# A change to a kernel

A Trainium2 kernel in raw Bass. Each change is traced through the code before it is run; then its result is given, and at the end why.

## The inputs

From the reference program:

~~~python
kernel_name = 'mk_perceiver_d1_seqx_r2_a6c956'
~~~

The reference program's inputs, by name, type and shape:

~~~text
x: float32 [8, 64, 512]
ctx_1024: float32 [8, 1601, 512]
L0_xattn_Wq: float32 [512, 512]
L0_xattn_bq: float32 [512]
L0_xattn_Wk: float32 [512, 512]
L0_xattn_bk: float32 [512]
L0_xattn_Wv: float32 [512, 512]
L0_xattn_bv: float32 [512]
L0_xattn_ln_gamma: float32 [512]
L0_xattn_ln_beta: float32 [512]
L0_attn_q_weight: float32 [512, 16, 32]
L0_attn_v_weight: float32 [512, 16, 32]
L0_attn_out_w: float32 [512, 512]
L0_attn_out_b: float32 [512]
L0_ffn_w_q: float32 [512, 512]
L0_ffn_w_k: float32 [512, 512]
L0_ffn_w_gate: float32 [512, 64]
L0_ffn_value_experts: float32 [8, 8, 512, 64]
L0_ffn_output_experts: float32 [8, 8, 64, 512]
~~~

## The kernel

This version passes the check below. Parts that the changes do not touch are left out, as marked.

~~~python
from contextlib import ExitStack
from math import sqrt
import concourse.bass as bass
from concourse import mybir
F32 = mybir.dt.float32
F32R = mybir.dt.float32r
BF16 = mybir.dt.bfloat16
ALU = mybir.AluOpType
ACT = mybir.ActivationFunctionType
AX_X = mybir.AxisListType.X
P = 128
MASKED = -1e30
LN_EPS = 1e-5
def perceiver_block(nc, a, out):
    B, S, D = a["x"].shape
    T = a["ctx_1024"].shape[1]
    N = B * S
    KC = D // P
    NT = N // P
# ... lines 20 to 24 left out
    D1 = D // H1
# ... lines 26 to 28 left out
    NG = S // 16
    INV1 = 1.0 / sqrt(D1)
# ... lines 31 to 33 left out
    assert (N, D, KC, NT, CH, NG) == (512, 512, 4, 4, 3, 4) and 0 < REM < P
    with ExitStack() as ctx:
# ... lines 36 to 43 left out
        xn = sb("xn", [P, NT, D])
        qT = sb("qT", [P, KC, N])
# ... lines 46 to 59 left out
        headmask = sb("headmask", [P, P])
        samepos = sb("samepos", [P, 8])
        apart = sb("apart", [P, 8], BF16)
        sqb = sb("sqb", [P, KC, NG, 4])
        rowrec = sb("rowrec", [P, KC, 4 * NG])
        causal = sb("causal", [P, 4 * P], BF16)
        neghalf = sb("neghalf", [P, S])
        cb = sb("cb", [P, KC, P])
# ... lines 68 to 94 left out
        vv = sxf[:, 0:NG * H1 * (D1 + 1)].rearrange("p (g h d) -> p g h d", g=NG, h=H1)
        vals = sxf[:, 0:NT * D].rearrange("p (i h e) -> p i h e", i=NT, h=H2)
        gmT = sxf[0:H2 * NE, 3136:3136 + N]
        oT = xn
        gate_rep = [wk, g32]
        o_buf = [mb, qT]
# ... lines 101 to 109 left out
        ps = ctx.enter_context(nc.psum_tensor("ps", [P, 8, 512], F32))
        acc, mir = ps[:, 0:3, :], ps[:, 3:6, :]
        bank = [ps[:, n, :] for n in range(8)]
        ld_x, ld_qv, ld_wq, ld_wv, ld_wk, ld_par = (sem(s) for s in ("ld_x", "ld_qv", "ld_wq", "ld_wv", "ld_wk", "ld_par"))
        ld_ctx = [sem(f"ld_ctx{c}") for c in range(CH + 1)]
        ld_first = sem("ld_first")
        first_hi, first_lo = sem("first_hi"), sem("first_lo")
        ld_bk, ld_bv, ld_wv2, ld_wg = (sem(s) for s in ("ld_bk", "ld_bv", "ld_wv2", "ld_wg"))
        ld_w = [sem("ld_w0"), sem("ld_w1")]
        consts, bfconst = sem("consts"), sem("bfconst")
        c_mm, c_done, ld_bq = sem("c_mm"), sem("c_done"), sem("ld_bq")
        s_stats, s_aggr, s_var, s_rstd, s_norm = (
            [sem(f"{s}{n}") for n in range(4)] for s in ("s_stats", "s_aggr", "s_var", "s_rstd", "s_norm"))
        xT_mm, xT_hi, xT_lo = sem("xT_mm"), sem("xT_hi"), sem("xT_lo")
        w_hi, w_lo = sem("w_hi"), sem("w_lo")
        q_mm, q_done = sem("q_mm"), sem("q_done")
        ctx_hi, ctx_lo, ctx_sum, sum_out = (sem(s) for s in ("ctx_hi", "ctx_lo", "ctx_sum", "sum_out"))
        gram_mm, cr_act, cr_dve, g_up, mir_mm, g_add, gt_mm, gh_done, gl_done = (
            sem(s) for s in ("gram_mm", "cr_act", "cr_dve", "g_up", "mir_mm", "g_add", "gt_mm", "gh_done", "gl_done"))
        m_mm, m_done, kv_mm, kv_done = (sem(s) for s in ("m_mm", "m_done", "kv_mm", "kv_done"))
        half_ones, s_mm, srow_done, sT_mm, s_done, r_mm, pick_done = (
            sem(s) for s in ("half_ones", "s_mm", "srow_done", "sT_mm", "s_done", "r_mm", "pick_done"))
        bk_near, rk_near, rv_sum, right_near, rb_done, r2_mm, r2_done = (
            sem(s) for s in ("bk_near", "rk_near", "rv_sum", "right_near", "rb_done", "r2_mm", "r2_done"))
        att_mm, y_done, xb_done, z_done, x1_done, ob_done = (
            sem(s) for s in ("att_mm", "y_done", "xb_done", "z_done", "x1_done", "ob_done"))
        qq_done, vv_mm, vv_done, samepos_done = (sem(s) for s in ("qq_done", "vv_mm", "vv_done", "samepos_done"))
        d_mm, d_add, d_exp, sqb_mm, sqb_done, d_rec, nv_mm, nv_done, vv_ones = (
            sem(s) for s in ("d_mm", "d_add", "d_exp", "sqb_mm", "sqb_done", "d_rec", "nv_mm", "nv_done", "vv_ones"))
        lg_mm, mx_done, nm_done, e_done, eT_mm, eT_done = (
            sem(s) for s in ("lg_mm", "mx_done", "nm_done", "e_done", "eT_mm", "eT_done"))
        pT_mm, pT_hi, pT_lo, op_mm, x2_done = (sem(s) for s in ("pT_mm", "pT_hi", "pT_lo", "op_mm", "x2_done"))
        k_done, wg_hi_done, wg_lo_done, gl_mm, gT_done, gl2_mm, ge_done, g_step, gm_done = (
            sem(s) for s in ("k_done", "wg_hi_done", "wg_lo_done", "gl_mm", "gT_done", "gl2_mm", "ge_done", "g_step", "gm_done"))
        gmT_mm, gmT_done, gm_stored = (sem(s) for s in ("gmT_mm", "gmT_done", "gm_stored"))
        ld_rep = [sem("ld_rep0"), sem("ld_rep1")]
        v_zero, v_mm, v_gated, v_added = (sem(s) for s in ("v_zero", "v_mm", "v_gated", "v_added"))
        e_rec, e_scaled, num_mm, oT_done = (sem(s) for s in ("e_rec", "e_scaled", "num_mm", "oT_done"))
        o_mul, o_hi, o_lo, out_mm, fin, st_out = (sem(s) for s in ("o_mul", "o_hi", "o_lo", "out_mm", "fin", "st_out"))
        block = ctx.enter_context(nc.Block())
        W_Q1, W_OUT, W_Q2, W_K2, W_VE, W_OE = 0, 1, 2, 3, 4, 4 + NE
        w_fixed = [a["qw"], a["owT"], a["wq2"], a["wk2"]]
        def blocks(w):
            return w.rearrange("(k p) n -> p k n", p=P)
        def half(h):
            return slice(4 * h, 4 * h + 4)
        def parts(e):
            return NT * (e + 1) if e < 2 else 2 * NT + e - 1
        def of_tile(i):
            return slice(i * P, (i + 1) * P)
        def num_tile(i):
            return bank[i][:, :].rearrange("p (k n) -> p k n", n=P)
        def chunk(c):
            return (slice(ROWS * c, ROWS * c + ROWS), P) if c < CH else (slice(CH * ROWS, CH * ROWS + 1), REM)
        def upper(t, bank_step):
            return t[:, 0:3 * bank_step].rearrange("p (m n) -> p m n", m=3)[:, :, 0:3 * P]
        def last_block(t):
            return t[:, 15 * P:16 * P]
        def lower(t):
            return t[:, P:16 * P].rearrange("p (m n) -> p m n", m=3)[:, :, 2 * P:4 * P]
        def xT_bank(n, k):
            return (6 + k % 2, (1, 2, 4, 5)[k], k)[n]
        def pair_base(n, h):
            return KC * (2 * n - 1) + KC * h
        def q2_bank(c):
            return bank[(7, 6, 4, 5)[c]]
# ... lines 176 to 182 stand in the diff
            return t[D1 * j:D1 * j + D1, D1 * c:D1 * c + D1]
        def by_head_of(t):
            return t.rearrange("p (c j d) -> p c j d", j=4, d=D1)
        def spread_heads(t):
            return t[:, 0:P].rearrange("p (c d) -> p c d", d=D1).unsqueeze(2).broadcast_to([P, KC, 4, D1])
        near_heads = headmask[:, :].rearrange("p (j d) -> p j d", d=D1).unsqueeze(1).broadcast_to([P, KC, 4, D1])
        def right_of(b):
            return raw[0:64, 4 + b, :] if b < B - 1 else psum_tmp[0:64, :]
        def rank2_bank(b):
            return bank[(1, 2, 0, 4, 1, 2, 4)[b]]
        def by_tile(t):
            return t.rearrange("p (c j d) -> p c j d", j=4, d=D1)
        def near4(rows):
            return hm4[rows, :].unsqueeze(1).unsqueeze(3).broadcast_to([rows.stop - rows.start, KC, 4, D1])
        def pair(n):
            return slice(2 * P * n, 2 * P * n + 2 * P)
        def near_heads_of(c):
            return kv[:, 2 * c:2 * c + 2, :].rearrange("p k n -> p (k n)")
        def near_bank(j):
            return (1, 2, 4, 5)[j]
        def num_bank(c, g):
            return ((0, 3), (6, 7), (1, 2), (4, 5))[c][g // 2]
        def num_heads(c):
            pairs = ps[:, 0:4:3, :] if c == 0 else ps[:, num_bank(c, 0):num_bank(c, 0) + 2, :]
            return pairs[:, :, 0:8 * (D1 + 1)].rearrange("p k (h d) -> p k h d", d=D1 + 1)
        def turn_bank(c):
            return bank[(0, 3, 1, 2)[c]]
        def natural(t):
            return t.rearrange("p (t s q) -> p s t q", t=B, q=8)
        def grouped(t):
            return t.rearrange("p (s t q) -> p s t q", t=B, q=8)
        def out_bank(i):
            return bank[(7, 6, 4, 5)[i]]
        def three(pe, dst, wh, wl, xh, xl, first, last):
            pe.matmul(dst, wh, xh, start=first, stop=False)
            pe.matmul(dst, wh, xl, start=False, stop=False)
            return pe.matmul(dst, wl, xh, start=False, stop=last)
        @block.sync
        def _(sp):
            def load_ctx(b, c):
                r, k = chunk(c)
                if c < CH:
                    src = a["ctx_1024"][b, c * P * ROWS:(c + 1) * P * ROWS, :].rearrange("(p r) d -> p r d", r=ROWS)
                else:
                    src = a["ctx_1024"][b, CH * P * ROWS:T, :].rearrange("p (r d) -> p r d", r=1)
                sp.dma_start(raw[0:k, r, :], src).then_inc(ld_ctx[c], 16)
            for t in (0, 2):
                sp.dma_start(raw[:, t:t + 2, :], a["ctx_1024"][0, 0:P * ROWS, :].rearrange("(p r) d -> p r d", r=ROWS)[:, t:t + 2, :]
                             ).then_inc(ld_ctx[0] if t else ld_first, 16)
            load_ctx(0, 1)
            sp.dma_start(xres[:, :, :], a["x"].rearrange("b s d -> (b s) d").rearrange("(i p) d -> p i d", p=P)).then_inc(ld_x, 16)
            load_ctx(0, 2)
            load_ctx(0, 3)
            sp.dma_start(mb[:, :, :], blocks(a["WqT"])).then_inc(ld_wq, 16)
            sp.dma_start(kv[:, 0:4, :], blocks(a["qw"])).then_inc(ld_qv, 16)
            sp.dma_start(kv[:, 4:8, :], blocks(a["vw"])).then_inc(ld_qv, 16)
            sp.dma_start(wv_raw, blocks(a["WvT"])).then_inc(ld_wv, 16)
            sp.dma_start(bq[:, :], a["bq"].rearrange("(k p) -> p k", p=P), allow_slow_non_contiguous=True).then_inc(ld_bq, 16)
            def next_ctx(b, c):
                sp.wait_ge(ctx_sum, b * NADD + (SUMMED[c] - NADD))
                load_ctx(b, c)
            next_ctx(1, 0)
            next_ctx(1, 1)
# ... lines 246 to 298 left out
        def _(pool):
            pool.memset(ident[:, :], 0.0).then_inc(consts, 1)
            pool.memset(identb[:, :], 0.0).then_inc(consts, 1)
            pool.memset(headmask[:, :], 1.0).then_inc(consts, 1)
# ... lines 303 to 316 left out
            hm = headmask[:, :].rearrange("p (h d) -> p h d", d=D1)
            pool.affine_select(out=hm, in_=hm, compare_op=ALU.is_ge, fill=0.0, base=0,
                               pattern=[[-D1, 4], [0, D1]], channel_multiplier=1).then_inc(consts, 1)
            pool.wait_ge(consts, 10 + NE)
            pool.affine_select(out=hm, in_=hm, compare_op=ALU.is_ge, fill=0.0, base=D1 - 1,
                               pattern=[[D1, 4], [0, D1]], channel_multiplier=-1).then_inc(consts, 1)
# ... lines 323 to 391 left out
        def _(act):
            def xT_high(n, ks=range(KC)):
                for k in ks:
                    act.wait_ge(xT_mm, KC * (n + n // 2) + k + 1)
                    act.activation(gh[:, k, :], bank[xT_bank(n, k)][:, :], ACT.Copy).then_inc(xT_hi, 1)
            def ctx_high(b, c, first):
# ... lines 398 to 401 left out
                act.activation(hi[0:k, r, :], raw[0:k, r, :], ACT.Copy).then_inc(ctx_hi, 1)
            def first_high(c, t):
# ... lines 404 to 408 left out
                act.activation(hi[:, r, :], raw[:, r, :], ACT.Copy).then_inc(first_hi if t < ROWS - 1 else ctx_hi, 1)
            def cross_rows(b):
# ... lines 411 to 413 left out
                for m in range(2):
                    act.activation(cross[:, m, :], bank[3 + m][:, :], ACT.Copy).then_inc(cr_act, 1)
                if isinstance(b, int) and b == B - 1:
                    act.wait_ge(s_mm, 1)
                    act.activation(srow, bank[7][:, :], ACT.Copy).then_inc(srow_done, 1)
# ... lines 419 to 422 left out
            def upper_copy():
                act.activation(upper(g32f, 5 * P), acc[:, :, 0:3 * P], ACT.Copy).then_inc(g_up, 1)
                act.activation(last_block(g32f), acc[:, 2, 3 * P:4 * P], ACT.Copy).then_inc(g_up, 1)
            def gh_high(b):
# ... lines 427 to 430 left out
                act.activation(lower(ghf), mir[:, 0:2, :].rearrange("p m n -> p (m n)")[:, 0:6 * P].rearrange("p (m n) -> p m n", m=3),
                               ACT.Copy).then_inc(gh_done, 1)
                act.activation(upper(ghf, 5 * P), upper(g32f, 5 * P), ACT.Copy).then_inc(gh_done, 1)
                act.activation(last_block(ghf), last_block(g32f), ACT.Copy).then_inc(gh_done, 1)
            def m_copy(b, ms=range(KC)):
                for m in ms:
                    act.wait_ge(m_mm, b * 4 + m + 1)
                    act.activation(mb[:, m, :], bank[6 + m % 2][:, :], ACT.Copy).then_inc(m_done, 1)
# ... lines 439 to 442 left out
            act.wait_ge(ld_wq, 16)
            act.activation(wvh[:, :, :], mb[:, :, :], ACT.Copy).then_inc(w_hi, 1)
            xT_high(0, (0, 1))
            act.wait_ge(gram_mm, 4)
            for m in range(2):
                act.activation(cross[:, m, :], bank[3 + m][:, :], ACT.Copy).then_inc(cr_act, 1)
            xT_high(0, (2, 3))
            upper_copy()
            ctx_high(1, 0, False)
            act.wait_ge(gt_mm, 1)
            act.activation(lower(g32f), mir[:, 0:2, :].rearrange("p m n -> p (m n)")[:, 0:6 * P].rearrange("p (m n) -> p m n", m=3),
                           ACT.Copy).then_inc(gh_done, 1)
            ctx_high(1, 1, False)
            ctx_high(1, 2, False)
            act.wait_ge(ld_wv, 16)
            act.wait_ge(q_mm, KC)
            act.activation(wvh[:, :, :], wv_raw, ACT.Copy).then_inc(w_hi, 1)
            act.wait_ge(gh_done, 1)
            act.wait_ge(g_add, 5)
            act.activation(gh[:, :, :], g32[:, :, :], ACT.Copy).then_inc(gh_done, 2)
            ctx_high(1, 3, False)
            cross_rows(1)
            ctx_high(2, 0, False)
            m_copy(0)
            gh_high(1)
            with act.Fori(2, B - 1) as b:
                for c in range(1, 4):
                    ctx_high(b, c, False)
                cross_rows(b)
                ctx_high(b + 1, 0, False)
                m_copy(b - 1)
                gh_high(b)
            for c in range(1, 4):
                ctx_high(B - 1, c, False)
            cross_rows(B - 1)
            def w_high(n, slot, count):
                act.wait_ge(ld_w[slot], 16 * count)
                act.activation(hi[:, half(slot), :], raw[:, half(slot), :], ACT.Copy).then_inc(w_hi, 1)
            m_copy(B - 2, (0,))
            act.wait_ge(sT_mm, 1)
            act.activation(scol[:, :, :].rearrange("p k (b r) -> p k b r", r=4),
                           bank[7][:, :].rearrange("p (k b r) -> p k b r", k=KC, b=B)[:, :, :, 0:4], ACT.Copy).then_inc(s_done, 1)
            m_copy(B - 2, (1,))
            w_high(W_Q1, 0, 1)
            m_copy(B - 2, (2,))
            def right_part(b):
                act.wait_ge(right_near, 1)
                act.activation(right_of(b), right, ACT.Copy, scale=batch_of[:, b:b + 1]).then_inc(rb_done, 1)
            for b in range(4):
                right_part(b)
            m_copy(B - 2, (3,))
            gh_high(B - 1)
            for b in range(4, B):
                right_part(b)
            m_copy(B - 1)
            def xT_pair_high(n, h):
                for k in range(KC):
                    act.wait_ge(xT_mm, pair_base(n, h) + k + 1)
                    act.activation(gh[:, k, pair(h)], bank[xT_bank(n, k)][:, pair(h)], ACT.Copy).then_inc(xT_hi, 1)
            xT_pair_high(1, 0)
            xT_pair_high(1, 1)
            w_high(W_OUT, 1, 1)
            for k in range(KC):
# ... lines 506 to 514 stand in the diff
            def values_out(g):
                act.wait_ge(vv_mm, g + 1)
                act.activation(vv[:, g, :, 0:D1], vv_bank(g)[:, :].rearrange("p (h d) -> p h d", d=D1), ACT.Copy,
                               scale=INV1).then_inc(vv_done, 1)
# ... lines 519 to 525 stand in the diff
            nearness(2)
            nearness(3)
            near_high(0)
            near_high(1)
            w_high(W_Q2, 0, 2)
            near_high(2)
            near_high(3)
            def exps(u):
                act.wait_ge(nm_done, u + 1)
                if u >= 2:
                    act.wait_ge(eT_mm, u - 1)
                for s in range(4):
                    act.activation(ering[:, u % 2, s * P:(s + 1) * P], bank[u % 2][:, s * P:(s + 1) * P], ACT.Exp,
                                   bias=negmax[:, u % 2, s:s + 1], scale=1.0, accum_out=esum[:, u % 2, s:s + 1]).then_inc(e_done, 1)
            act.wait_ge(ld_wg, 16)
            act.wait_ge(wg_hi_done, 1)
            act.activation(wg_hi, wg_raw, ACT.Copy).then_inc(wg_hi_done, 1)
            xT_pair_high(2, 0)
            act.wait_ge(op_mm, NT)
            w_high(W_K2, 1, 2)
            xT_pair_high(2, 1)
            for k in range(KC):
                act.wait_ge(q_mm, 2 * KC + k + 1)
                act.activation(qT[:, k, :], q2_bank(k)[:, :], ACT.Copy, scale=SCALE2).then_inc(q_done, 1)
            w_high(W_VE, 0, 3)
            act.wait_ge(gl_mm, 1)
            act.activation(gateT[0:H2 * NE, :], bank[0][0:H2 * NE, :], ACT.Copy).then_inc(gT_done, 1)
            act.wait_ge(gl2_mm, 1)
            act.activation(gates, bank[1][:, 0:NT * H2 * NE], ACT.Exp, scale=-1.0).then_inc(ge_done, 1)
            act.wait_ge(q_mm, 4 * KC)
            w_high(W_VE + 1, 1, 3)
            def expert_high(w, used):
                act.wait_ge(ld_w[w % 2], 16 * (3 + w // 2))
                act.wait_ge(used[0], used[1])
                act.activation(hi[:, half(w % 2), :], raw[:, half(w % 2), :], ACT.Copy).then_inc(w_hi, 1)
            for e in range(NE):
                if e:
                    expert_high(e + 1, (v_mm, e * NT))
                if e < 4:
                    exps(2 * e)
                    exps(2 * e + 1)
                if e == 0:
                    act.wait_ge(gmT_mm, 1)
                    act.activation(gmT, bank[2][0:H2 * NE, :], ACT.Copy).then_inc(gmT_done, 1)
            def o_high(e, i):
                act.wait_ge(o_mul, NT * e + i + 1)
                act.activation((wvh, gh)[e][:, :, of_tile(i)], o_buf[e][:, :, of_tile(i)], ACT.Copy).then_inc(o_hi, 1)
            o_high(0, 0)
            o_high(0, 1)
            o_high(0, 2)
            expert_high(NE + 1, (v_mm, NE * NT))
            o_high(0, 3)
            for i in range(NT):
                o_high(1, i)
            for e in range(2, NE):
                expert_high(NE + e, (out_mm, e - 1))
                act.wait_ge(o_mul, parts(e))
                act.activation((wvh, gh)[e % 2][:, :, :], o_buf[e % 2][:, :, :], ACT.Copy).then_inc(o_hi, 1)
        @block.tensor
        def _(pe):
            def value_query_products():
                pe.wait_ge(ld_qv, 32)
                pe.wait_ge(g_up, 2)
                for c in range(KC):
                    for k in range(KC):
                        for j in range(4):
                            cols = slice(c * P + D1 * j, c * P + D1 * j + D1)
                            mm = pe.matmul(head_block(bank[0], c, j), kv[:, k, cols], kv[:, 4 + k, cols], start=(k == 0), stop=(k == KC - 1))
                mm.then_inc(c_mm, 1)
            def transposes_2(h):
                if h:
                    pe.wait_ge(xT_lo, pair_base(2, h))
                for i in (2 * h, 2 * h + 1):
                    pe.wait_ge(s_norm[3], i + 1)
                    for k in range(KC):
                        mm = pe.transpose(bank[xT_bank(2, k)][:, i * P:(i + 1) * P], xn[:, i, k * P:(k + 1) * P], ident[:, :])
                        if i % 2:
                            mm.then_inc(xT_mm, 1)
            def first_transposes(part):
# ... lines 605 to 608 left out
                for k in (2 * part, 2 * part + 1):
                    for i in range(NT):
                        pe.wait_ge(s_norm[0], i + 1)
                        mm = pe.transpose(bank[xT_bank(0, k)][:, i * P:(i + 1) * P], xn[:, i, k * P:(k + 1) * P], ident[:, :])
                    mm.then_inc(xT_mm, 1)
            def first_queries(cs):
                for c in cs:
                    if c == 0:
                        pe.wait_ge(w_lo, 1)
                    if c >= 2:
                        pe.wait_ge(q_done, c - 1)
# ... lines 620 to 679 left out
            def g_transposes(b):
                pe.wait_ge(g_add, b * 5 + 5)
                for n, (row, col) in enumerate(((3, 0), (0, 1), (0, 2), (1, 2), (1, 3), (2, 3))):
                    mm = pe.transpose(mir[:, n // 4, (n % 4) * P:(n % 4 + 1) * P], g32[:, row, col * P:(col + 1) * P], ident[:, :])
                mm.then_inc(gt_mm, 1)
            def m_part(b, m, first):
                if first and m == 0:
                    pe.wait_ge(w_lo, 2)
                    pe.wait_ge(q_done, KC)
# ... lines 689 to 700 left out
            def kv_part(b):
# ... lines 702 to 705 left out
                for c in range(KC):
                    for k in range(KC):
                        for j in range(4):
                            cols = slice(c * P + D1 * j, c * P + D1 * j + D1)
                            mm = pe.matmul(head_block(bank[6], c, j), wk[:, k, cols], mb[:, k, cols],
                                           start=(k == 0 and not (last and c)), stop=(k == KC - 1 and not last), skip_group_check=last)
                if last:
                    for c in range(KC):
                        for j in range(4):
                            cols = slice(c * P + D1 * j, c * P + D1 * j + D1)
# ... lines 716 to 752 left out
                for k in range(KC):
                    mm = pe.transpose(bank[7][:, k * P:(k + 1) * P], srow[:, k * P:(k + 1) * P], ident[:, :])
                mm.then_inc(sT_mm, 1)
            def sum_rows():
                pe.wait_ge(g_up, 2 * B)
                pe.wait_ge(s_done, 1)
                pe.wait_ge(ld_wv2, 16)
                for k in range(KC):
                    pe.matmul(bank[0][32:64, :], scol[:, k, :], wk[:, k, :], start=(k == 0), stop=(k == KC - 1))
                    mm = pe.matmul(bank[0][0:32, :], scol[:, k, :], wv_again[:, k, :], start=(k == 0), stop=(k == KC - 1))
                mm.then_inc(r_mm, 1)
            def rank2(b):
                if b == 0:
                    pe.wait_ge(bk_near, 1)
                    pe.wait_ge(rk_near, 1)
                pe.wait_ge(rb_done, b + 1)
                if b == 2:
                    pe.wait_ge(right_near, 1)
                if b == 3:
                    pe.wait_ge(gl_done, 3 * B - 2)
                if b >= 4:
                    pe.wait_ge(r2_done, (1, 2, 4)[b - 4])
                for c in range(KC):
                    cols = slice(c * P, (c + 1) * P)
                    mm = pe.matmul(rank2_bank(b)[:, cols], left[:, cols], right_of(b)[:, cols], start=True, stop=True)
                mm.then_inc(r2_mm, 1)
            def attend(i):
                if i == 0:
                    pe.wait_ge(mir_mm, B)
                    pe.wait_ge(g_add, 5 * B)
                if i == 1:
                    pe.wait_ge(rk_near, 1)
                    pe.wait_ge(right_near, 1)
                pe.wait_ge(r2_done, min(2 * i + 2, B - 1))
                if i == NT - 1:
                    pe.wait_ge(kv_done, B)
                for c in range(KC):
                    for b in (2 * i, 2 * i + 1):
                        cols = slice(c * P, (c + 1) * P)
                        p0 = S * (b % 2)
                        mm = pe.matmul(att_bank(i)[p0:p0 + S, cols], qT[:, c, b * S:(b + 1) * S], kv[:, b, cols],
                                       start=True, stop=True)
                mm.then_inc(att_mm, 1)
            row_sums()
            m_part(B - 2, 0, False)
            turn_sums()
            mirror(B - 1)
            pe.wait_ge(s_done, 1)
            m_part(B - 2, 1, False)
            sum_rows()
            m_part(B - 2, 2, False)
            m_part(B - 2, 3, False)
            g_transposes(B - 1)
            kv_part(B - 2)
            for b in range(4):
                rank2(b)
            attend(0)
            attend(1)
            for b in range(4, B - 1):
                rank2(b)
            attend(2)
            def transposes_1(i):
                pe.wait_ge(s_norm[2], i + 1)
                for k in range(KC):
# ... lines 817 to 824 stand in the diff
                        if c == 0:
                            pe.wait_ge(xT_lo, KC + KC * n + k + 1)
                        cols = slice(c * P, (c + 1) * P)
                        mm = three(pe, q1_bank(c)[:, pair(n)], hi[:, k, cols], lo[:, k, cols], gh[:, k, pair(n)], gl[:, k, pair(n)],
                                   k == 0, k == KC - 1)
                    if n:
                        mm.then_inc(q_mm, 1)
            for m in range(KC):
                m_part(B - 1, m, False)
            pe.wait_ge(r2_done, B - 1)
            transposes_1(0)
            transposes_1(1)
            kv_part(B - 1)
            pe.wait_ge(xT_lo, 2 * KC)
# ... lines 839 to 847 stand in the diff
                else:
                    pe.wait_ge(d_add, 4)
                for j in range(4):
                    pe.matmul(bank[near_bank(j)][:, :], identb[:, :], apart[:, :].unsqueeze(1).broadcast_to([P, S, 8]),
                              start=True, stop=False, skip_group_check=True)
                pe.wait_ge(qq_done, 2 * p + 2)
                for cg in range(2):
                    for j in range(4):
                        row = slice(D1 * j, D1 * j + D1)
                        other = xn[row, 2 * p:2 * p + 2, :].rearrange("p c (g s n) -> p (c g) s n", s=2, n=S)[:, :, cg, :]
                        pe.matmul(ps[S * cg:S * cg + S, near_bank(j), :], neghalf[row, :], other, start=False, stop=False,
                                  skip_group_check=True)
                pe.wait_ge(q_done, KC + 2 * p + 2)
                for c in range(2):
                    for g in range(NG):
                        for cg in range(2):
                            tok = slice(g * P + S * cg, g * P + S * cg + S)
                            for j in range(4):
                                row = slice(D1 * j, D1 * j + D1)
                                dst = ps[S * cg:S * cg + S, near_bank(j), c * 2 * P + g * S:c * 2 * P + g * S + S]
# ... lines 868 to 888 stand in the diff
                    pe.wait_ge(vv_ones, 1)
                    pe.wait_ge(vv_done, NG)
                if c == 2:
                    pe.wait_ge(d_add, 8)
                for g in range(NG):
                    for j in range(4):
                        for cg in range(2):
                            row = slice(S * cg, S * cg + S)
                            col = (g % 2) * 4 + j
                            mm = pe.matmul(bank[num_bank(c, g)][row, col * (D1 + 1):(col + 1) * (D1 + 1)],
                                           near_heads_of(c)[row, j * 2 * P + g * S:j * 2 * P + g * S + S],
                                           vv[row, g, 4 * c + j, :], start=True, stop=True, skip_group_check=True)
                mm.then_inc(nv_mm, 1)
            def turn_values(c):
                pe.wait_ge(nv_done, c + 1)
                for g in range(NG):
                    tok = slice(g * P, (g + 1) * P)
# ... lines 906 to 913 stand in the diff
            turn_values(0)
            turn_values(1)
            def transpose_e(u):
                pe.wait_ge(e_scaled, u + 1)
                if u < 2:
                    pe.wait_ge(gmT_done, 1)
                else:
                    pe.wait_ge(eT_done, u - 1)
                for s in range(4):
                    mm = pe.transpose(bank[2 + u % 2][:, s * P:(s + 1) * P], ering[:, u % 2, s * P:(s + 1) * P], ident[:, :])
                mm.then_inc(eT_mm, 1)
            def out_part(i, ks):
                for k in ks:
                    pe.wait_ge(pT_lo, k + 1)
                    rows = slice(i * P, (i + 1) * P)
                    mm = three(pe, out_bank(i)[:, :], wvh[:, k, rows], wvl[:, k, rows], hi[:, 4 + k, :], lo[:, 4 + k, :],
                               k == 0, k == KC - 1)
                if k == KC - 1:
                    mm.then_inc(op_mm, 1)
            pe.wait_ge(w_lo, 4)
            near_values(2)
            out_part(0, (0, 1))
            near_values(3)
            out_part(1, (0, 1))
            turn_values(2)
            turn_values(3)
            out_part(2, (0, 1))
            for i in range(3):
                out_part(i, (2, 3))
            out_part(3, range(KC))
            def turn_gates():
                pe.wait_ge(gT_done, 1)
                ne = H2 * NE
                for i in range(NT):
                    mm = pe.transpose(bank[1][:, i * ne:(i + 1) * ne], gateT[0:ne, i * P:(i + 1) * P], ident[0:ne, 0:ne])
                mm.then_inc(gl2_mm, 1)
            def queries(c, h):
                if h == 0:
                    pe.wait_ge(x2_done, c + 1)
                for k in range(KC):
                    if c == 0:
                        pe.wait_ge(xT_lo, pair_base(2, h) + k + 1)
                    cols = slice(c * P, (c + 1) * P)
                    mm = three(pe, q2_bank(c)[:, pair(h)], hi[:, k, cols], lo[:, k, cols], gh[:, k, pair(h)], gl[:, k, pair(h)],
                               k == 0, k == KC - 1)
                if h:
                    mm.then_inc(q_mm, 1)
            def keys(c):
                for k in range(KC):
                    cols = slice(c * P, (c + 1) * P)
                    mm = three(pe, bank[(2, 3, 0, 1)[c]][:, :], hi[:, 4 + k, cols], lo[:, 4 + k, cols], gh[:, k, :], gl[:, k, :],
                               k == 0, k == KC - 1)
                mm.then_inc(q_mm, 1)
            pe.wait_ge(pT_lo, KC)
            transposes_2(0)
            pe.wait_ge(w_lo, 5)
            for c in range(3):
                queries(c, 0)
            transposes_2(1)
            queries(3, 0)
            for c in range(KC):
                queries(c, 1)
            pe.wait_ge(wg_lo_done, 1)
# ... lines 977 to 986 left out
            def logits_2(i):
                rows = slice(i * P, (i + 1) * P)
                if i == 0:
                    pe.wait_ge(k_done, KC)
                    pe.wait_ge(q_done, 2 * KC + 4)
# ... lines 992 to 996 left out
                for n in range(4):
                    for hh in range(2):
                        j = slice(D2 * hh, D2 * hh + D2)
                        mm = pe.matmul(bank[hh][:, n * P:(n + 1) * P], qT[j, n, rows], mb[j, n, rows], start=False, stop=(n == 3))
# ... lines 1001 to 1062 left out
        def _(dve):
            def norm_front(n, i):
                src = xn if n == 1 else xres
# ... lines 1066 to 1070 left out
            def norm_back(n, i):
                src = xn if n == 1 else xres
                dve.wait_ge(s_rstd[n], i + 1)
                dve.tensor_scalar(xn[:, i, :], src[:, i, :], mv[:, i, 0:1], rstd[:, i:i + 1],
# ... lines 1075 to 1079 left out
            def query_copy(k):
                dve.wait_ge(q_mm, k + 1)
                dve.tensor_scalar(qT[:, k, :], bank[6 + k % 2][:, :], bq[:, k:k + 1], INV1, ALU.add, ALU.mult).then_inc(q_done, 1)
# ... lines 1083 to 1156 left out
            dve.tensor_tensor(by_head_of(cb[:, :, :].rearrange("p k n -> p (k n)")), spread_heads(bank[0]), near_heads,
# ... lines 1158 to 1202 left out
            dve.tensor_tensor(by_tile(left[top, :]), by_tile(left[top, :]), near4(top), ALU.mult).then_inc(bk_near, 1)
            w_low(W_Q1, 0)
            dve.wait_ge(r_mm, 1)
            dve.wait_ge(ld_bv, 16)
            dve.scalar_tensor_tensor(out=right[top, :], in0=right[top, :], scalar=float(T), in1=bank[0][top, :],
                                     op0=ALU.mult, op1=ALU.add).then_inc(rv_sum, 1)
            dve.tensor_tensor(by_tile(left[low, :]), by_tile(bank[0][low, :]), near4(low), ALU.mult).then_inc(rk_near, 1)
            dve.wait_ge(rv_sum, 1)
            dve.wait_ge(pick_done, 3)
            dve.tensor_tensor(by_tile(right), by_tile(right), near4(slice(0, 64)), ALU.mult).then_inc(right_near, 1)
            gl_lower(B - 1)
            kv_copy(B - 2)
            def rank2_add(b):
                dve.wait_ge(r2_mm, b + 1)
                dve.wait_ge(kv_done, b + 1)
                dve.tensor_tensor(kv[:, b, :], kv[:, b, :], rank2_bank(b)[:, :], ALU.add).then_inc(r2_done, 1)
            def part1_out(i):
                dve.wait_ge(s_norm[0], i + 1)
                dve.wait_ge(att_mm, i + 1)
                dve.tensor_tensor(xn[:, i, :], xn[:, i, :], att_bank(i)[:, :], ALU.add).then_inc(y_done, 1)
                dve.wait_ge(y_done, i + 1)
                norm_front(1, i)
                dve.wait_ge(s_aggr[1], i + 1)
                if i == 0:
                    dve.wait_ge(ld_par, 48)
                dve.scalar_tensor_tensor(out=z[:, i, :], in0=xn[:, i, :], scalar=mv[:, i, 0:1], in1=gamma[:, :],
                                         op0=ALU.subtract, op1=ALU.mult).then_inc(z_done, 1)
            def part1_residual(i):
                dve.wait_ge(s_rstd[1], i + 1)
                dve.wait_ge(z_done, i + 1)
                dve.wait_ge(xb_done, i + 1)
                dve.scalar_tensor_tensor(out=xres[:, i, :], in0=z[:, i, :], scalar=rstd[:, i:i + 1], in1=xres[:, i, :],
                                         op0=ALU.mult, op1=ALU.add).then_inc(x1_done, 1)
                dve.wait_ge(x1_done, i + 1)
                norm_front(2, i)
            def xT_pair_low(n, h, ks):
                for k in ks:
                    dve.wait_ge(xT_hi, pair_base(n, h) + k + 1)
                    dve.tensor_tensor(gl[:, k, pair(h)], bank[xT_bank(n, k)][:, pair(h)], gh[:, k, pair(h)].bitcast(F32),
                                      ALU.subtract).then_inc(xT_lo, 1)
            for b in range(4):
                rank2_add(b)
            gl_upper(B - 1)
            part1_out(0)
            rank2_add(4)
            rank2_add(5)
            part1_out(1)
            rank2_add(6)
            part1_residual(0)
            part1_out(2)
            part1_residual(1)
            norm_back(2, 0)
            part1_residual(2)
            norm_back(2, 1)
            norm_back(2, 2)
            xT_pair_low(1, 0, range(KC))
            kv_copy(B - 1)
            part1_out(3)
            part1_residual(3)
            norm_back(2, 3)
            xT_pair_low(1, 1, range(KC))
            dve.memset(vv[:, :, :, D1:D1 + 1], 1.0).then_inc(vv_ones, 1)
            w_low(W_OUT, 1)
# ... lines 1266 to 1273 stand in the diff
                                      row, ALU.add).then_inc(d_add, 1)
            def values_out(g):
                dve.wait_ge(vv_mm, g + 1)
                dve.tensor_scalar(vv[:, g, :, 0:D1], vv_bank(g)[:, :].rearrange("p (h d) -> p h d", d=D1), INV1, None,
                                  ALU.mult).then_inc(vv_done, 1)
            def near_norm(c):
                dve.wait_ge(nv_mm, c + 1)
                dve.reciprocal(rowrec[:, c, :].rearrange("p (k h) -> p k h", k=2), num_heads(c)[:, :, :, D1]).then_inc(d_rec, 1)
                dve.wait_ge(d_rec, c + 1)
                per_head = rowrec[:, c, :].rearrange("p (k h) -> p k h", k=2).unsqueeze(3).broadcast_to([P, 2, 8, D1])
                dve.tensor_tensor(mb[:, c, :].rearrange("p (k h d) -> p k h d", k=2, d=D1), num_heads(c)[:, :, :, 0:D1], per_head,
                                  ALU.mult).then_inc(nv_done, 1)
            def near_low(c):
                dve.wait_ge(pT_hi, c + 1)
                dve.tensor_tensor(natural(wvl[:, c, :]), grouped(turn_bank(c)[:, :]), natural(wvh[:, c, :].bitcast(F32)),
                                  ALU.subtract).then_inc(pT_lo, 1)
            near_add(0)
            near_add(1)
            values_out(2)
            values_out(3)
            near_add(2)
            near_norm(0)
            near_add(3)
            near_norm(1)
            near_low(0)
            near_low(1)
            near_norm(2)
            near_norm(3)
            near_low(2)
            near_low(3)
            def unit_max(u):
                dve.wait_ge(lg_mm, u // 2 + 1)
                if u >= 2:
                    dve.wait_ge(e_done, 4 * (u - 1))
                blocks4 = bank[u % 2][:, :].rearrange("p (s n) -> p s n", n=P)
                dve.tensor_reduce(rz[:, u % 2, :], blocks4, AX_X, ALU.max).then_inc(mx_done, 1)
                dve.wait_ge(mx_done, u + 1)
                dve.tensor_scalar(negmax[:, u % 2, :], rz[:, u % 2, :], -1.0, None, ALU.mult).then_inc(nm_done, 1)
            def unit_scale(u):
                dve.wait_ge(e_done, 4 * (u + 1))
                dve.reciprocal(erec[:, u % 2, :], esum[:, u % 2, :]).then_inc(e_rec, 1)
                dve.wait_ge(e_rec, u + 1)
                e = ering[:, u % 2, :].rearrange("p (s n) -> p s n", n=P)
                dve.tensor_tensor(e, e, erec[:, u % 2, :].unsqueeze(2).broadcast_to([P, 4, P]), ALU.mult).then_inc(e_scaled, 1)
            def unit_eT(u, dst):
                dve.wait_ge(eT_mm, u + 1)
                dve.tensor_copy(dst, bank[2 + u % 2][:, :]).then_inc(eT_done, 1)
            w_low(W_Q2, 0)
            dve.wait_ge(wg_hi_done, 2)
            dve.tensor_tensor(wg_lo, wg_raw, wg_hi.bitcast(F32), ALU.subtract).then_inc(wg_lo_done, 1)
            def part2_out(i):
                dve.wait_ge(op_mm, i + 1)
                dve.wait_ge(ob_done, i + 1)
                dve.tensor_tensor(xres[:, i, :], xres[:, i, :], out_bank(i)[:, :], ALU.add).then_inc(x2_done, 1)
                dve.wait_ge(x2_done, i + 1)
            part2_out(0)
            norm_front(3, 0)
            part2_out(1)
            norm_front(3, 1)
            norm_back(3, 0)
            norm_back(3, 1)
            part2_out(2)
            xT_pair_low(2, 0, range(KC))
# ... lines 1337 to 1395 left out
            def o_times(e, i):
# ... lines 1397 to 1400 left out
                else:
                    dve.wait_ge(oT_done, i + 1)
                    dve.wait_ge(ld_rep[1], 32)
                    dve.tensor_tensor(qT[:, :, of_tile(i)], oT[:, :, of_tile(i)], gate_rep[1][:, :, of_tile(i)], ALU.mult).then_inc(o_mul, 1)
# ... lines 1405 to 1443 left out
def kernel(x, ctx_1024, L0_xattn_Wq, L0_xattn_bq, L0_xattn_Wk, L0_xattn_bk, L0_xattn_Wv, L0_xattn_bv,
# ... lines 1445 to 1449 left out
    D = x.shape[-1]
# ... lines 1451 to 1472 left out
~~~

## The check

Each version is built for the chip and then run in the instruction-level simulator with its race detector on. The run must end, and the outputs must be finite and agree with the reference within bounds. A version can fail by a data race, a semaphore race, a deadlock, NaN or inf, wrong values, a read of memory that it has not written, or a refusal by the build. The simulator fills memory that was never written with NaN and refuses most reads of bytes that still belong to an earlier tile.

## Change 1, to the kernel above

~~~diff
--- before.py
+++ after.py
@@ -176,7 +176,9 @@
         def q1_bank(c):
             return bank[(3, 0, 6, 7)[c]]
         def vv_bank(g):
-            return bank[(0, 6, 7, 3)[g]]
+            return bank[(6, 7, 3, 0)[g]]
+        def norm_bank(c):
+            return bank[(3, 0)[c // 2]]
         def att_bank(i):
             return bank[(5, 0, 3, 7)[i]]
         def head_block(t, c, j):
@@ -506,9 +508,10 @@
                 act.wait_ge(q_mm, KC + k + 1)
                 act.activation(grouped(qT[:, k, :]), natural(q1_bank(k)[:, :]), ACT.Copy).then_inc(q_done, 1)
                 act.activation(grouped(xn[:, k, :]), natural(q1_bank(k)[:, :]), ACT.Square).then_inc(qq_done, 1)
-            act.wait_ge(sqb_mm, 1)
-            act.activation(sqb[:, :, :, :].rearrange("p c g j -> p (c g j)"), bank[3][:, 0:KC * NG * 4], ACT.Copy,
-                           scale=-0.5).then_inc(sqb_done, 1)
+            def norms_out(m):
+                act.wait_ge(sqb_mm, m + 1)
+                act.activation(sqb[:, 2 * m:2 * m + 2, :, :].rearrange("p c g j -> p (c g j)"), norm_bank(2 * m)[:, 0:2 * NG * 4],
+                               ACT.Copy, scale=-0.5).then_inc(sqb_done, 1)
             def nearness(c):
                 act.wait_ge(d_add, 2 * c + 2)
                 act.activation(near_heads_of(c), near_heads_of(c), ACT.Exp, scale=2.0 * INV1).then_inc(d_exp, 1)
@@ -519,7 +522,9 @@
             def near_high(c):
                 act.wait_ge(pT_mm, c + 1)
                 act.activation(natural(wvh[:, c, :]), grouped(turn_bank(c)[:, :]), ACT.Copy).then_inc(pT_hi, 1)
+            norms_out(0)
             nearness(0)
+            norms_out(1)
             nearness(1)
             values_out(0)
             values_out(1)
@@ -817,8 +822,16 @@
                     mm = pe.transpose(bank[xT_bank(1, k)][:, i * P:(i + 1) * P], xn[:, i, k * P:(k + 1) * P], ident[:, :])
                     if i % 2:
                         mm.then_inc(xT_mm, 1)
-            def project_1(n):
-                for c in range(KC):
+            def half_norms(c):
+                pe.wait_ge(qq_done, c + 1)
+                for g in range(NG):
+                    col = (c % 2 * NG + g) * 4
+                    mm = pe.matmul(norm_bank(c)[:, col:col + 4], xn[:, c, g * P:(g + 1) * P],
+                                   headmask[:, :].rearrange("p (h d) -> p h d", d=D1)[:, :, 0], start=True, stop=True)
+                if c % 2:
+                    mm.then_inc(sqb_mm, 1)
+            def project_1(n, cs):
+                for c in cs:
                     if n == 0:
                         pe.wait_ge(y_done, (3, 2, 0, 4)[c])
                     for k in range(KC):
@@ -839,9 +852,12 @@
             transposes_1(2)
             attend(NT - 1)
             pe.wait_ge(w_lo, 3)
-            project_1(0)
+            project_1(0, range(KC))
             transposes_1(3)
-            project_1(1)
+            project_1(1, range(3))
+            half_norms(0)
+            project_1(1, range(3, KC))
+            half_norms(1)
             def distances(p):
                 if p == 0:
                     pe.wait_ge(samepos_done, 2)
@@ -868,21 +884,15 @@
                                 mm = pe.matmul(dst, qT[row, 2 * p + c, tok], qT[row, 2 * p + c, tok], start=False, stop=True,
                                                skip_group_check=True)
                 mm.then_inc(d_mm, 1)
-            def half_norms():
+            def head_values(g):
+                if g == 0:
+                    pe.wait_ge(qq_done, KC)
+                if g >= 2:
+                    pe.wait_ge(sqb_done, g - 1)
                 for c in range(KC):
-                    pe.wait_ge(qq_done, c + 1)
-                    for g in range(NG):
-                        mm = pe.matmul(bank[3][:, (c * NG + g) * 4:(c * NG + g) * 4 + 4], xn[:, c, g * P:(g + 1) * P],
-                                       headmask[:, :].rearrange("p (h d) -> p h d", d=D1)[:, :, 0], start=True, stop=True)
-                mm.then_inc(sqb_mm, 1)
-            def head_values():
-                for g in range(NG):
-                    if g == NG - 1:
-                        pe.wait_ge(sqb_done, 1)
-                    for c in range(KC):
-                        pe.wait_ge(q_done, KC + c + 1)
-                        mm = pe.matmul(vv_bank(g)[:, c * P:(c + 1) * P], qT[:, c, g * P:(g + 1) * P], cb[:, c, :], start=True, stop=True)
-                    mm.then_inc(vv_mm, 1)
+                    pe.wait_ge(q_done, KC + c + 1)
+                    mm = pe.matmul(vv_bank(g)[:, c * P:(c + 1) * P], qT[:, c, g * P:(g + 1) * P], cb[:, c, :], start=True, stop=True)
+                mm.then_inc(vv_mm, 1)
             def near_values(c):
                 pe.wait_ge(d_exp, c + 1)
                 if c == 0:
@@ -906,8 +916,12 @@
                     mm = pe.transpose(turn_bank(c)[:, tok], mb[:, c, tok], ident[:, :])
                 mm.then_inc(pT_mm, 1)
             distances(0)
-            half_norms()
-            head_values()
+            head_values(0)
+            half_norms(2)
+            head_values(1)
+            half_norms(3)
+            head_values(2)
+            head_values(3)
             distances(1)
             near_values(0)
             near_values(1)
@@ -1266,8 +1280,8 @@
             def near_add(c):
                 dve.wait_ge(d_mm, c // 2 + 1)
                 for m in range(2):
-                    if c == 0 and m == 0:
-                        dve.wait_ge(sqb_done, 1)
+                    if c % 2 == 0 and m == 0:
+                        dve.wait_ge(sqb_done, c // 2 + 1)
                     row = sqb[:, c, :, 2 * m:2 * m + 2].rearrange("p g j -> p j g").unsqueeze(3).broadcast_to([P, 2, NG, S])
                     dve.tensor_tensor(near_heads_of(c)[:, 4 * P * m:4 * P * m + 4 * P].rearrange("p (j g n) -> p j g n", j=2, n=S),
                                       ps[:, near_bank(2 * m):near_bank(2 * m) + 2, pair(c % 2)].rearrange("p j (g n) -> p j g n", n=S),
~~~

### Trace

1. The hunks, in order.
- Helpers: `vv_bank` goes from (0,6,7,3) to (6,7,3,0). New `norm_bank(c)` gives bank 3 for c=0,1 and bank 0 for c=2,3.
- ACT: one copy of `bank[3]` into `sqb` becomes `norms_out(m)`. It waits for `sqb_mm` m+1, copies 32 columns into `sqb[:, 2m:2m+2]` and increments `sqb_done`.
- ACT order: `norms_out(0)`, `nearness(0)`, `norms_out(1)`, `nearness(1)`, values 0 and 1.
- PE: `half_norms(c)` is defined per c, with `sqb_mm` incremented for odd c. `project_1` takes `cs`.
- PE calls: `project_1(1, range(3))`, `half_norms(0)`, `project_1(1, [3])`, `half_norms(1)`.
- PE: `head_values(g)` is per g, with waits on `qq_done` and `sqb_done`. The order is hv0, hn2, hv1, hn3, hv2, hv3.
- DVE: `near_add` waits for `sqb_done` c//2+1 at c=0 and c=2.

2. Helpers, run by value. Norm columns are `(c % 2 * NG + g) * 4`: c=0 and c=2 give 0..15, c=1 and c=3 give 16..31. ACT reads `norm_bank(2 * m)[:, 0:32]`: bank 3 for m=0, bank 0 for m=1. The destination `p (c g j)` over two c is 32 elements in the same order. Shapes and layout agree, and scale -0.5 is kept.

3. `half_norms(0)`: does it overwrite bank 3 too early? Bank 3 holds `q1_bank(0)`. ACT reads it twice for k=0, first the Copy with `q_done`, then the Square with `qq_done`. PE waits for `qq_done` 1. Formerly `distances(0)` had also waited for `q_done` KC+2, and that wait now comes later. The Square is behind the Copy on one ACT queue, which the Trainium skill's PSUM page calls strict FIFO. FIFO issue alone is not a statement on completion. The operands help: both instructions stream the same 512 columns of the same bank through one pipeline, and the later one's finished read of the last column follows the earlier one's. A tracker that refused to credit ACT's own order is a small remaining risk here.

4. Is `xn[:, 0, :]` written before `half_norms(0)` reads it? The Square writes it and carries `qq_done` 1, so yes. The Square itself waits for `q_mm` KC+1, which PE raises after `transposes_1(3)`, the last reader of the old `xn`. That relation is not moved.

5. `headmask` now has a PE read ahead of `pe.wait_ge(samepos_done, 2)`. Is Pool's last `affine_select` ordered before it? DVE consumed the same mask through `near_heads` when forming `cb`, far earlier in its stream. PE then waits on later DVE work, such as `r2_done` B-1 and, in `project_1`, `xT_lo` up to 3*KC. DVE's own wait on `consts` is in lines left out, but that printed `cb` read needs the finished mask. The order passes through DVE to PE.

6. `project_1(1, range(3, KC))`. For c=3 and n=1 neither the `y_done` nor the `xT_lo` wait applies. PE already met all `xT_lo` waits for n=1 at c=0, and bank 7's `y_done` 4 at n=0. `q_mm` goes KC+1, +2, +3, then +4 after `half_norms(0)`. ACT k=0 needs only KC+1, so `half_norms(0)` is served without c=3: no cycle.

7. `half_norms(1)` waits for `qq_done` 2, writes bank 3 columns 16..31 and raises `sqb_mm` to 1. ACT touches bank 3 next only in `norms_out(0)`, behind that value. Does `start=True` destroy columns 0..15? The skill's PSUM page says the bits are cleared, not the data, and each norm matmul is its own start/stop group. The finished columns survive.

8. `distances(0)` uses banks 1, 2, 4, 5 while ACT may read bank 3: disjoint. It waits for `qq_done` 2 and `q_done` KC+2, both reachable.

9. `head_values(0)` waits for `qq_done` 4, writes bank 6 (q1 c=2) and waits for `q_done` KC+1..KC+4. All ACT reads of q1 banks are behind `qq_done` 4. `half_norms(2)` writes bank 0 (q1 c=1), free by the same wait. `head_values(1)` takes bank 7 (q1 c=3), also free. `half_norms(3)` fills bank 0 columns 16..31; `sqb_mm` becomes 2.

10. `head_values(2)` writes bank 3 and waits for `sqb_done` 1, raised by `norms_out(0)`, the reader of bank 3. `head_values(3)` writes bank 0 and waits for `sqb_done` 2, raised by `norms_out(1)`, the reader of bank 0. The pairing is right.

11. Deadlock question: `norms_out(1)` stands behind `nearness(0)`, which needs `d_add` 2. `near_add(0)` on DVE needs `d_mm` 1 (PE past `distances(0)`) and `sqb_done` 1 (from `norms_out(0)`). Neither needs any head values. So `d_add` 2 arrives, `nearness(0)` runs, `norms_out(1)` gets `sqb_mm` 2, and PE reaches hv3. `near_add(1)` needs nothing further; `d_add` 4 frees `nearness(1)` and later `distances(1)`. DVE's `values_out(2)` and `(3)` need `vv_mm` 3 and 4. PE reaches both before `distances(1)`. No ring.

12. `sqb` reads: c=0 waits for 1, and c=1 reads the half already written. c=2 waits for 2, c=3 follows on DVE. `norms_out(1)` may overlap `near_add(1)`: elements 32..63 against 16..31, disjoint.

13. Value readers: ACT reads banks 6 and 7 for g=0,1; DVE reads banks 3 and 0 for g=2,3. While DVE reads bank 3, PE may write bank 0, another bank. `near_values(0)` writes banks 0 and 3 after `vv_done` 4, which needs all four readers. `near_values(1)` writes 6 and 7 behind the same wait. `vv_done` still totals 4.

14. Removed waits: `sqb_done` 1 at the last g is replaced per bank; the per-c `qq_done` waits stay. Whether an unseen queue waits on `sqb_mm` or `sqb_done` is in lines left out; none is printed. The later overwrite of `xn` in `norm_back(3, 0)` follows `op_mm` 1, after all norm matmuls on PE.

15. Weighing: no certain fault appears. The riskiest new access is `half_norms(0)` writing bank 3 early, closed by `pe.wait_ge(qq_done, c + 1)`. Next is bank 0 reused by hv3, closed by `pe.wait_ge(sqb_done, g - 1)`. The forecast is a pass.

Verdict before the run: it passes the check (chance of passing: 91 in 100).

### Result

The version passed the check. It also gave the right result on a Trainium2 chip.

## Why change 1 passed

A near version failed with a data race:

~~~text
PsumBankConflict: PSUM bank conflict (core 0): PE WRITE(ps) and the earlier Activation READ(ps) both use PSUM bank 6, partitions 0-31, and nothing orders them: the earlier instruction is Activation instruction #160 and engine PE is only synchronized with Activation instructions through #158.
Prior Instruction I-687 : ACT Activation out=[dt.float32@xn_set+1024:[[2048, 128], [1, 512]]] in=[dt.float32@ps_set+3072:[[4096, 128], [8, 8], [64, 8], [1, 8]], 0, 1, 0] func=ActivationFunctionType.Square  update:S[qq_done]++1
[cut]
~~~

From that version to this one:

~~~diff
--- before.py
+++ after.py
@@ -886,4 +886,6 @@
                 mm.then_inc(d_mm, 1)
             def head_values(g):
+                if g == 0:
+                    pe.wait_ge(qq_done, KC)
                 if g >= 2:
                     pe.wait_ge(sqb_done, g - 1)
~~~

The place most easily broken is the first bank that `head_values(0)` writes. `vv_bank(0)` is now bank 6, which is also `q1_bank(2)`. ACT reads that bank twice: the Copy raises `q_done`, then the Square raises `qq_done`. Formerly `half_norms()` waited for all four `qq_done` counts before any head value. Now only `half_norms(0)` and `half_norms(1)` come before `head_values(0)`, so PE has seen `qq_done` 2, and `distances(0)` asks for no more. The new `pe.wait_ge(qq_done, KC)` at g == 0 puts all four Squares before the write to bank 6, and also before the writes to bank 7 and bank 0 that follow.

The near version lacks just that wait and its `if g == 0:`. Its message names Activation #160: a Square reading `ps_set+3072`, which is 6 * 512 and so bank 6, and writing `xn_set+1024`, which is k = 2. PE was synchronized through #158, which by the Copy/Square alternation is the Square of k = 1, carrying `qq_done` 2. The c = 0 matmul's `q_done` KC+1 wait adds nothing later.

The deciding rule is in the skill's PSUM page and the message: two engines must be ordered per bank and quadrant. The version with the line passed in the simulator and gave the right result on the chip; no chip run of the near version is shown.

The trace in hindsight. Step 9 decided it: it gave `head_values(0)` bank 6, q1 c=2, and closed the hazard with `qq_done` 4, the line the near version lacks. Step 15 named the early write of bank 3 by `half_norms(0)` as the riskiest access and left bank 6 out, though the near run failed there. Step 3 argued from the streaming of two ACT reads, which is a guess; the pass settles its doubt about the tracker for the simulator. Step 14 left open an unseen waiter on `sqb_mm` or `sqb_done`; the pass shows none that breaks. Step 5 rested on DVE's left-out `consts` wait.

To carry over. When a block whose waits covered later writers is split or moved, and PSUM banks are reassigned, list every reader of each bank's previous contents and check that the writer's waits order it after the last reader, here through `qq_done` and not `q_done`.
